# A change to a kernel

A Trainium2 kernel in raw Bass. Each change is traced through the code before it is run; then its result is given, and at the end why.

## The inputs

The reference program's inputs, by name, type and shape:

~~~text
x: float32 [64, 64, 512]
itok_B_0_7: int32 [64]
L0_cond_Wg: float32 [512, 2048]
L0_cond_Wu: float32 [512, 2048]
L0_cond_Wd: float32 [2048, 512]
L0_cond_Ag: float32 [8, 512, 16]
L0_cond_Bg: float32 [8, 16, 2048]
L0_cond_Au: float32 [8, 512, 16]
L0_cond_Bu: float32 [8, 16, 2048]
L0_cond_Ad: float32 [8, 2048, 16]
L0_cond_Bd: float32 [8, 16, 512]
L1_cond_weights: float32 [8, 64, 64]
~~~

## The kernel

This version passes the check below. Parts that the changes do not touch are left out, as marked.

~~~python
from contextlib import ExitStack
import concourse.bass as bass
from concourse import mybir
F32 = mybir.dt.float32
F32R = mybir.dt.float32r
I32 = mybir.dt.int32
ALU = mybir.AluOpType
ACT = mybir.ActivationFunctionType
P = 128
BATCH, SEQ, D, I = 64, 64, 512, 2048
ADAPTERS, RANK = 8, 16
CH = I // P
KT = D // P
GROUPS, GT, HALF = 4, 1024, 512
STEPS = GROUPS * CH
SLOTS = GT // SEQ
QUADS, QS = 4, 4
QT, QR = QS * SEQ, QS * RANK
BLK = 2 * HALF
WB = 2 * P
PIECE = 2
PIECES = CH // PIECE
# ... lines 23 to 26 left out
HD = D // 2
# ... lines 28 to 31 left out
A11, A12, A22, S1, S2, S3, S4 = range(7)
# ... lines 33 to 41 left out
def cond_resid_kernel(nc, x, xg, idx, packed, wd, a_gu, b_thrice, a_d, b_d, w1, slot_mask, tok_mask, eye, out):
    ctx = ExitStack()
    with ctx:
        def sem(name):
            return ctx.enter_context(nc.semaphore(name))
# ... lines 47 to 51 left out
        xo_hi = [at(f"xo_hi{k}", 32768 + k * 8192, [P, BLK], F32R) for k in range(7)]
# ... lines 53 to 55 left out
        w_hi = [at(f"w_hi{i}", 102400 + i * 14336, [P, 7 * WB], F32R) for i in range(2)]
        w_lo = [at(f"w_lo{i}", 102400 + i * 14336 + 7168, [P, 7 * WB], F32R) for i in range(2)]
        p1_s = at("p1_s", 131072, [P, HALF])
        p5_s = at("p5_s", 133120, [P, HALF])
        u2_s = at("u2_s", 135168, [P, HALF])
        v22 = at("v22", 137216, [P, HALF])
        h_f = [at(f"h_f{i}", 139264 + i * KIB4, [P, GT]) for i in range(2)]
        bq = [at(f"bq{i}", 147456 + i * 16384, [P, 2, PARTS, PIECE, WB], F32R) for i in range(2)]
        bq_raw = [at(f"bq_raw{i}", 147456 + i * 16384, [P, 2, PARTS, PIECE, WB]) for i in range(2)]
        bq_high = at("bq_high", 159744, [P, 2, PIECE, WB], F32R)
        t_st = [at(f"t_st{i}", 176128 + i * 12288, [P, 2, PARTS, 2, QT], F32R) for i in range(2)]
        a_raw = [at(f"a_raw{i}", 186368 + i * 12288, [P, QS, KT * 2, RANK]) for i in range(2)]
        a_raw_first = [at(f"a_raw_first{q}", 131072 + q * 2048, [P, QS, KT * 2, RANK]) for q in range(QUADS)]
        aq = [at("aq", 200704, [P, KT * 2, 2, RANK, 2])] + [at(f"aq{q}", 202752 + q * 2048, [P, KT * 2, 2, RANK, 2])
                                                          for q in range(1, QUADS)]
        t_f = at("t_f", 202752, [QR, 2, QT])
        hs1, hs2, hs3 = [at(f"hs{i + 1}", 205312 + i * 2048, [P, HALF]) for i in range(3)]
        tab_bd = at("tab_bd", 188416, [P, D])
        tab_bd_hi = at("tab_bd_hi", 192512, [P, D], F32R)
# ... lines 75 to 90 left out
        xs = [at(f"xs{i}", o, [P, 2, D]) for i, o in enumerate((188416, 139264, 143360))]
        x1_hi = at("x1_hi", 180224, [P, 2, D], F32R)
        x1_lo = at("x1_lo", 184320, [P, 2, D], F32R)
        bd_m = [at(f"bd_m{i}", o, [P, 2, D], F32R) for i, o in enumerate((192512, 135168))]
# ... lines 95 to 104 left out
        ps = [ctx.enter_context(nc.psum_tensor(f"ps{i}", [P, 2 * D], F32)) for i in range(4)]
        RA = [ps[0][:, 0:D], ps[2][:, 0:D]]
        RB = [ps[0][:, D:2 * D], ps[2][:, D:2 * D]]
        RC = [ps[1][:, 0:D], ps[3][:, 0:D]]
        RD = ps[3][:, D:2 * D]
        RT = ps[1][:, D:2 * D]
        T_BANKS = [RT, RA[1], RB[1], RC[1]]
        h_dram = nc.dram_tensor("h_dram", (PAIRS, PRODUCTS, P, KC, P), F32, kind="Internal").ap()
        wd_dram = nc.dram_tensor("wd_dram", (2, P, KC, HD), F32, kind="Internal").ap()
        bd_dram = nc.dram_tensor("bd_dram", (ADAPTERS, 3, RANK, D), F32, kind="Internal").ap()
        w1_dram = nc.dram_tensor("w1_dram", (2, ADAPTERS, SEQ, SEQ), F32, kind="Internal").ap()
        idx_in, const_in = sem("idx_in"), sem("const_in")
        a_in = [sem(f"a_in{q}") for q in range(QUADS)]
        x_in = [sem(f"x_in{k}") for k in range(4)]
        w_in = [sem(f"w_in{i}") for i in range(2)]
        bq_in = [[sem(f"bq_in{pair}{i}") for i in range(2)] for pair in range(2)]
        bq_hi_done, bq_lo_done, bq_rest_done = sem("bq_hi_done"), sem("bq_lo_done"), sem("bq_rest_done")
        h_stored = [sem(f"h_stored{i}") for i in range(PRODUCTS)]
        hs1_done, hs2_done, hs3_done, hs4_done = sem("hs1_done"), sem("hs2_done"), sem("hs3_done"), sem("hs4_done")
        x_added = {k: sem(f"x_added_{n}") for k, n in ((T1, "t1"), (T2, "t2"), (T3, "t3"), (NT4, "nt4"))}
        b12_hi_done, b12_lo_done = sem("b12_hi_done"), sem("b12_lo_done")
        x_hi_done, x_lo_done = sem("x_hi_done"), sem("x_lo_done")
        w_added, w_hi_done, w_lo_done = sem("w_added"), sem("w_hi_done"), sem("w_lo_done")
        a_ordered, t_done, t_masked = sem("a_ordered"), sem("t_done"), sem("t_masked")
        t_hi_done, t_lo_done = sem("t_hi_done"), sem("t_lo_done")
# ... lines 130 to 137 stand in the diff
        wd_in = [sem(f"wd_in{i}") for i in range(PRODUCTS)]
        wd12_in, wdy_in, wd21_early = sem("wd12_in"), sem("wdy_in"), sem("wd21_early")
        t1_done, t3_done, t2_done, n4_done = sem("t1_done"), sem("t3_done"), sem("t2_done"), sem("n4_done")
        wdt3_stored, wdn4_stored = sem("wdt3_stored"), sem("wdn4_stored")
        wd_hi_done, wd_lo_done = sem("wd_hi_done"), sem("wd_lo_done")
        h_in = [sem(f"h_in{i}") for i in range(4)]
        h_hi_done, h_lo_done = sem("h_hi_done"), sem("h_lo_done")
        ad_in = sem("ad_in")
        ad_diff_done, ad_hi_done, ad_lo_done = sem("ad_diff_done"), sem("ad_hi_done"), sem("ad_lo_done")
# ... lines 147 to 165 left out
        y_stored = [sem(f"y_stored{i}") for i in range(3)]
        y_last_stored = sem("y_last_stored")
        def number(eng, b):
            return eng.value_load(idx_i[0:1, b:b + 1], min_val=0, max_val=ADAPTERS - 1)
        def seq_of(p, b):
            g, i = divmod(p, PPG)
            return g * SLOTS + (b // 2) * (SLOTS // 2) + 2 * i + b % 2
        def banks(p):
            a, b = ps[2 * (p % 2)], ps[2 * (p % 2) + 1]
# ... lines 175 to 182 stand in the diff
            g, c = divmod(s, CH)
            return piece_of(g, c // PIECE) * PIECE + c % PIECE
        def fresh(s):
            return s < STEPS and (s < CH or s % CH >= PIECE)
        def load_no(s):
            return s - PIECE * (s // CH)
        block = ctx.enter_context(nc.Block())
        @block.sync
        def _(sp):
# ... lines 192 to 207 left out
            def store_even(s):
                sp.wait_ge(h1_done, s + 1)
                store_op(s, H11, h_f[0], 0)
            def store_odd(s):
                sp.wait_ge(h2_done, s + 1)
                store_op(s, H22, h_f[1], HALF)
                sp.wait_ge(h1_done, s + 1)
                store_op(s, H12, h_f[1], 0)
            slot_numbers = {}
            def gather(n, b):
                g, k = divmod(n, PIECES)
                pair, j = divmod(b, SLOTS // 2)
# ... lines 220 to 223 left out
                for part, lo, end, count in rows:
                    sp.dma_start(bq_raw[n % 2][lo:end:2, pair, part, :, :].rearrange("r k c -> r (k c)"),
                                 b_thrice[piece_of(g, k), bass.ds(slot_numbers[g * SLOTS + b], 1), 0:count]
                                 .rearrange("a r c -> (a r) c")).then_inc(bq_in[pair][n % 2], 16)
            def gather_pair(n, pair):
                if n >= 2:
                    sp.wait_ge(p4_done, 2 * n - 2)
                for b in range(pair * SLOTS // 2, (pair + 1) * SLOTS // 2):
                    gather(n, b)
# ... lines 233 to 241 left out
            def load_wd12():
                sp.wait_ge(x_lo_done, 7 * GROUPS)
                sp.wait_ge(t_lo_done, 2 * QUADS * GROUPS)
# ... lines 245 to 267 left out
            def load_wd21():
                sp.wait_ge(p7_done, STEPS)
# ... lines 270 to 309 left out
                    r = (b % 2) * 3 * RANK
                    sp.dma_start(bd_m[p % 2][r:r + 3 * RANK, b // 2, :].bitcast(F32),
                                 bd_dram[bass.ds(a, 1)].rearrange("a e r d -> (a e r) d")).then_inc(bd_in[p % 2], 16)
            load_w(0)
            sp.dma_start(xst[B11][:, :], xg[0, :, B11]).then_inc(x_in[B11], 16)
            sp.dma_start(xst[B12][:, :], xg[0, :, B12]).then_inc(x_in[B12], 16)
            load_w(1)
            sp.wait_ge(idx_in, 16)
            for b in range(SLOTS):
# ... lines 319 to 331 stand in the diff
                    store_odd(s - 1)
                if 5 <= s % CH < 13 and s // CH + 1 < GROUPS:
                    for b in range(2 * (s % CH - 5), 2 * (s % CH - 4)):
                        b += (s // CH + 1) * SLOTS
                        slot_numbers[b] = number(sp, b)
                if s % CH == 2 and s // CH + 1 < GROUPS:
                    load_x(s // CH + 1)
                if s == STEPS - CH + 1:
                    load_wd11()
# ... lines 341 to 379 left out
        def _(pool):
            def gather_a(g, q):
                if g:
                    pool.wait_ge(a_ordered, g * QUADS + q)
# ... lines 384 to 390 left out
            def order_a(g, q):
                pool.wait_ge(a_in[q], 16 * QS * (g + 1))
                pool.wait_ge(t_done, g * QUADS + q)
# ... lines 394 to 462 left out
            for q in range(QUADS):
# ... lines 464 to 494 left out
        def _(act):
# ... lines 496 to 501 left out
            def hi(dst, src):
                return act.activation(dst, src, ACT.Copy)
            def x_hi(g, k):
# ... lines 505 to 509 left out
                if g == 0 and src == NT4:
                    act.wait_ge(p7_done, 1)
                if g:
                    freed = (p1_done, p5_done, p6_done, p2_done, p7_done, p3_done, p4_done)[k]
                    act.wait_ge(freed, CH * g)
                hi(xo_hi[k][:, :], xst[src][:, :]).then_inc(x_hi_done, 1)
            def w_hi_raw(s):
# ... lines 517 to 519 left out
                hi(w_hi[s % 2][:, 0:3 * WB], raw[s % 2][:, 0:3 * WB]).then_inc(w_hi_done, 1)
            def w_hi_first(part):
                act.wait_ge(w_in[0], 16)
                cols = (slice(0, WB), slice(WB, 3 * WB), slice(3 * WB, 4 * WB))[part]
                hi(w_hi[0][:, cols], raw[0][:, cols]).then_inc(w_hi_done, 1)
            def x_hi_b12():
                act.wait_ge(x_in[B12], 16)
                hi(xo_hi[6][:, :], xst[B12][:, :]).then_inc(b12_hi_done, 1)
            def w_hi_sum(s, half):
                act.wait_ge(w_added, 4 * (load_no(s) - 1) + 3 + half)
                a = half * 2 * WB
                hi(w_hi[s % 2][:, 3 * WB + a:5 * WB + a], wsum[:, a:a + 2 * WB]).then_inc(w_hi_done, 1)
            def order_a_first(q):
                act.wait_ge(a_in[q], 16 * QS)
                for i in range(2):
                    two = 2 * (1 - i if q % 2 == 0 else i)
                    m = hi(aq[q][:, :, i, :, :], a_raw_first[q][:, two:two + 2, :, :].rearrange("p s k r -> p k r s"))
# ... lines 537 to 543 stand in the diff
                hi(bq[n % 2][64:P, pair, 0:PARTS:2, :, :], bq_raw[n % 2][64:P, pair, 0:PARTS:2, :, :]).then_inc(bq_rest_done, 1)
            def t_hi(g, q):
                i = g * QUADS + q
                act.wait_ge(t_masked, i + 1)
                if g == GROUPS - 1 and q == 0:
                    act.wait_ge(tab_stored, 16 * 5)
                if i == 0:
                    act.wait_ge(t_zeroed, 1)
                if i == QUADS:
                    act.wait_ge(eye_done, 1)
                pair, h = divmod(q, 2)
                t, c, side = t_st[g % 2], slice((1 - h) * P, (2 - h) * P), slice(h * P, (h + 1) * P)
# ... lines 556 to 580 stand in the diff
                hi(tab_w1_hi[:, :], tab_w1[:, :]).then_inc(tab_hi_done, 1)
            def wd_hi(op):
                lo_at = WLO if op in AD_SLOTS else HD
                if op == WDT1:
                    act.wait_ge(t1_done, 4)
                    act.wait_ge(wdt3_stored, 32)
                elif op == WDT2:
                    act.wait_ge(t2_done, 4)
                    act.wait_ge(p5_done, STEPS)
# ... lines 590 to 632 left out
                hi(td_hl[:, j, :, 2, :], src).then_inc(td_hi_done[j], 1)
            def td_turn(p, j):
                act.wait_ge(td_turned[j], p + 1)
                if p:
                    act.wait_ge((lora_11_done, lora_22_done)[j], p)
                    if j == 0:
                        act.wait_ge(product_done, PRODUCTS * p)
                ra, rb, rc, rd = banks(p)
                hi(td_t[0:3 * TR, j, :], (rb, rd)[j][0:3 * TR, 3 * P:4 * P]).then_inc(td_t_done[j], 1)
# ... lines 642 to 648 stand in the diff
            def x1_split_hi(p, j):
                if j == 0:
                    act.wait_ge(x11_done, p + 1)
                    act.wait_ge(x12_done, p + 1)
                else:
                    act.wait_ge(u3_added, p + 1)
                    act.wait_ge(x22_done, p + 1)
                if p:
                    act.wait_ge(mixed[j], p)
# ... lines 658 to 674 left out
            bq_hi(0, 0)
            bq_rest(0, 0)
            order_a_first(2)
            t_hi(0, 0)
            w_hi_sum(1, 0)
            t_hi(0, 1)
            order_a_first(3)
            t_hi(0, 2)
            x_first(T3)
            bq_hi(0, 1)
            bq_rest(0, 1)
# ... lines 686 to 692 stand in the diff
            hi(eye_r[:, :], eye_f[:, :]).then_inc(eye_done, 1)
            for s in range(1, STEPS - 1):
                g, c = divmod(s, CH)
                first, last = c == 0 and g > 0, c == CH - 1 and g + 1 < GROUPS
                more = fresh(s + 1)
                if first:
# ... lines 699 to 707 stand in the diff
                if last:
                    x_hi(g + 1, 1)
                if s == 1:
                    keep_u2(s)
                if more:
# ... lines 713 to 723 stand in the diff
                if s == 2 * CH + 2:
                    table_hi()
                silu_1(s)
                if last:
                    x_hi(g + 1, 4)
                    x_hi(g + 1, 5)
                if s == STEPS - 5:
                    wd_hi(WDT1)
                if s == STEPS - 3:
# ... lines 733 to 739 stand in the diff
            keep_u2(s)
            ad_hi(0, 0)
# ... lines 742 to 747 stand in the diff
                p, i = divmod(n, PRODUCTS)
                more = p + 1 < PAIRS
                if i == 0 and p:
                    x1_split_hi(p - 1, 0)
                if n == 0:
                    h_hi(1)
                if n + 2 < PAIRS * PRODUCTS:
                    h_hi(n + 2)
# ... lines 756 to 782 left out
        def _(dve):
# ... lines 784 to 797 left out
            def x_lo(g, k):
                dve.wait_ge(x_hi_done, x_turn(g, k) + 1)
                lo(xo_lo[k][:, :], xst[XOPS[k]][:, :], xo_hi[k][:, :]).then_inc(x_lo_done, 1)
            def w_add(s, k):
# ... lines 802 to 805 left out
                if k == 0:
# ... lines 807 to 809 left out
                    dve.tensor_tensor(w[0], c[3], c[2], ALU.add).then_inc(w_added, 1)
# ... lines 811 to 818 left out
            def w_lo_raw(s):
                dve.wait_ge(w_hi_done, 3 * load_no(s) + 1)
                lo(w_lo[s % 2][:, 0:3 * WB], raw[s % 2][:, 0:3 * WB], w_hi[s % 2][:, 0:3 * WB]).then_inc(w_lo_done, 1)
            def w_lo_first(part):
                dve.wait_ge(w_hi_done, part + 1)
                cols = (slice(0, WB), slice(WB, 3 * WB), slice(3 * WB, 4 * WB))[part]
                lo(w_lo[0][:, cols], raw[0][:, cols], w_hi[0][:, cols]).then_inc(w_lo_done, 1)
            def x_lo_b12():
# ... lines 827 to 844 stand in the diff
                lo(w_lo[s % 2][:, b:b + 2 * WB], wsum[:, a:a + 2 * WB], w_hi[s % 2][:, b:b + 2 * WB])\
                    .then_inc(w_lo_done, 1)
            def t_mask(g, q):
                i = g * QUADS + q
                dve.wait_ge(t_done, i + 1)
                if i:
                    dve.wait_ge(t_lo_done, 2 * i)
                    dve.wait_ge(t_rest_done, i)
                bank = T_BANKS[q] if g == 0 else RT
                for u in range(2):
                    rows = slice(u * QR, (u + 1) * QR)
                    m = dve.tensor_tensor(t_f[:, u, :].rearrange("p (b t) -> p b t", t=SEQ),
                                          bank[rows, 0:QT].rearrange("p (b t) -> p b t", t=SEQ),
                                          smask[rows, q % 2, :].unsqueeze(2).to_broadcast([QR, QS, SEQ]), ALU.mult)
                m.then_inc(t_masked, 1)
            def t_lo(g, q):
                i = g * QUADS + q
                pair, h = divmod(q, 2)
                t, c, side = t_st[g % 2], slice((1 - h) * P, (2 - h) * P), slice(h * P, (h + 1) * P)
                dve.wait_ge(t_hi_done, i + 1)
# ... lines 865 to 883 stand in the diff
                dve.tensor_tensor(u2_s[:, :], RC[s % 2], u2_s[:, :], ALU.add).then_inc(c12_done, 1)
            def make_h2(s):
                if s >= 2 and s % 2:
                    dve.wait_ge(h_stored[H22], 16 * (s // 2))
                    dve.wait_ge(hs1_done, s // 2)
                elif s >= 2:
                    dve.wait_ge(hs1_done, s // 2)
                    dve.wait_ge(hs3_done, s // 2)
                dve.wait_ge(silu2_done, s + 1)
                dve.wait_ge(v22_done, s + 1)
                dve.tensor_tensor(h_f[s % 2][:, HALF:GT], u2_s[:, :], v22[:, :], ALU.mult).then_inc(h2_done, 1)
            def make_h1(s):
# ... lines 896 to 898 left out
                dve.wait_ge(silu1_done, s + 1)
                dve.wait_ge(p4_done, s + 1)
                dve.tensor_tensor(h_f[s % 2][:, 0:HALF], RA[s % 2], p1_s[:, :], ALU.mult).then_inc(h1_done, 1)
            def make_s3(n):
                dve.wait_ge(h1_done, 2 * n + 1)
# ... lines 904 to 907 left out
            def make_s1(n):
# ... lines 909 to 911 left out
                dve.tensor_tensor(hs1[:, :], h_f[0][:, HALF:GT], h_f[1][:, HALF:GT], ALU.add).then_inc(hs1_done, 1)
# ... lines 913 to 917 left out
            def make_s4(n):
                dve.wait_ge(hs2_done, n + 1)
                dve.wait_ge(h1_done, 2 * n + 2)
# ... lines 921 to 962 left out
            def h_lo(n):
                dve.wait_ge(h_hi_done, n + 1)
                if n == 0:
                    dve.wait_ge(bq_lo_done, STEPS)
# ... lines 967 to 993 left out
            def td_add(p, j):
# ... lines 995 to 997 left out
                dve.tensor_tensor(td_f[:, j, :], (rb, rd)[j][:, HD:HD + TR], td_b[:, j, :], ALU.add).then_inc(td_sum[j], 1)
# ... lines 999 to 1009 left out
            def add_p1(p):
# ... lines 1011 to 1013 left out
                dve.tensor_tensor(dst, banks(p)[0][:, 0:HD], dst, ALU.add).then_inc(p1_added, 1)
            def add_p5(p):
                dve.wait_ge(product_done, PRODUCTS * p + HS1 + 1)
                dst = part_of(p, 1, 1)
                dve.tensor_tensor(dst, banks(p)[2][:, 0:HD], dst, ALU.add).then_inc(p5_added, 1)
            def add_u2(p):
                dve.wait_ge(product_done, PRODUCTS * p + HS2 + 1)
                dst = part_of(p, 0, 1)
                dve.tensor_tensor(dst, banks(p)[0][:, 0:HD], dst, ALU.add).then_inc(u2_added, 1)
            def add_p4(p):
                dve.wait_ge(lora_21_done, p + 1)
                dst = part_of(p, 1, 0)
                dve.tensor_tensor(dst, banks(p)[3][:, 0:HD], dst, ALU.add).then_inc(p4_added, 1)
            def add_u3(p):
# ... lines 1028 to 1030 left out
                dve.tensor_tensor(dst, banks(p)[0][:, 0:HD], dst, ALU.add).then_inc(u3_added, 1)
            def make_x11(p):
# ... lines 1033 to 1035 left out
                dve.tensor_tensor(dst, banks(p)[1][:, 0:HD], dst, ALU.add).then_inc(x11_done, 1)
            def make_x12(p):
# ... lines 1038 to 1040 left out
                dve.tensor_tensor(dst, banks(p)[2][:, 0:HD], dst, ALU.add).then_inc(x12_done, 1)
            def make_x22(p):
# ... lines 1043 to 1045 left out
                dve.tensor_tensor(dst, banks(p)[0][:, 0:HD], dst, ALU.add).then_inc(x22_done, 1)
# ... lines 1047 to 1049 left out
            def make_y(p, j):
                dve.wait_ge(mixed[j], p + 1)
                ra, rb, rc, rd = banks(p)
                dve.tensor_tensor(xs[p % 3][:, j, :], (rb, rd)[j], xs[p % 3][:, j, :], ALU.add).then_inc(y_done[j], 1)
            def x_first(op):
                x_lo(0, XOPS.index(op))
            for i in range(2):
                for pair in range(2):
                    m = dve.memset(t_st[i][:, pair, 1, :, :].bitcast(F32), 0.0)
# ... lines 1059 to 1073 left out
            bq_lo(0, 0)
            dve.wait_ge(const_in, 48)
            t_mask(0, 0)
            t_lo(0, 0)
            w_lo_sum(1, 0)
            t_mask(0, 1)
            x_add(0, 0, None)
            t_lo(0, 1)
            t_mask(0, 2)
            t_lo(0, 2)
            x_first(T3)
# ... lines 1085 to 1095 stand in the diff
            for s in range(1, STEPS - 1):
                g, c = divmod(s, CH)
                first, last = c == 0 and g > 0, c == CH - 1 and g + 1 < GROUPS
                more = fresh(s + 1)
                if s > 1:
                    make_h2(s - 1)
                    make_h1(s - 1)
                if first:
                    x_lo(g, 4)
                    x_lo(g, 5)
                    x_lo(g, 6)
                if more:
# ... lines 1108 to 1114 stand in the diff
                elif not last:
                    make_s3(s // 2)
                    if s >= 3:
                        make_s4(s // 2 - 1)
                if more:
                    w_lo_sum(s + 1, 0)
                    w_lo_sum(s + 1, 1)
                if last:
                    for k in range(3):
                        x_lo(g + 1, k)
                if 5 <= c < 9 and g + 1 < GROUPS:
                    t_mask(g + 1, c - 5)
# ... lines 1127 to 1134 stand in the diff
                    table_lo()
                if last:
                    x_lo(g + 1, 3)
                make_c22(s)
                if c == 14 and g + 1 < GROUPS:
                    x_add(g + 1, 3, None)
                make_c12(s)
                if last:
                    make_s3(s // 2)
# ... lines 1144 to 1155 left out
                if STEPS - 5 <= s < STEPS - 1:
                    m = (s - (STEPS - 5)) % 2 * 2
                    for k in (m, m + 1):
                        wd_lo_quarter(WDT1 if s < STEPS - 3 else WD11, k)
            s = STEPS - 1
            make_h2(s - 1)
            make_h1(s - 1)
            make_s3(s // 2)
            make_s4(s // 2 - 1)
# ... lines 1165 to 1174 stand in the diff
            make_c12(s)
            for n in range(PAIRS * PRODUCTS):
                p, i = divmod(n, PRODUCTS)
                more = p + 1 < PAIRS
                if i == 0 and p:
                    make_x12(p - 1)
                    make_x22(p - 1)
                    x1_split_lo(p - 1, 0)
                if i == 1:
# ... lines 1184 to 1244 left out
        def _(pe):
            def prod(bank, s, w, k, start):
                a = w * WB
                for kk in range(2):
                    wc, xc = slice(a + kk * P, a + (kk + 1) * P), slice(kk * HALF, (kk + 1) * HALF)
                    st = w_hi[s % 2][:, wc], w_lo[s % 2][:, wc]
                    mv = xo_hi[k][:, xc], xo_lo[k][:, xc]
                    pe.matmul(bank, st[0], mv[0], start=start and kk == 0, stop=False, skip_group_check=True)
                    pe.matmul(bank, st[0], mv[1], start=False, stop=False, skip_group_check=True)
                    m = pe.matmul(bank, st[1], mv[0], start=False, stop=kk == 1, skip_group_check=True)
                return m
            def lora(bank, s, u, pair, start):
                g, c = divmod(s, CH)
                b = bq[(s // PIECE) % 2]
                for i in range(PARTS):
                    m = pe.matmul(bank[:, i * P:i * P + QT], b[:, pair, i, c % PIECE, u * P:(u + 1) * P],
                                  t_st[g % 2][:, pair, i, u, :], start=start and i == 0, stop=i == PARTS - 1,
                                  skip_group_check=True)
                return m
            def lora_a(g, q):
                i = g * QUADS + q
                pe.wait_ge(a_ordered, i + 1)
                if q == 0:
                    for k in range(4):
                        pe.wait_ge(x_in[k], 16 * (g + 1))
                bank = T_BANKS[q] if g == 0 else RT
                if g:
                    pe.wait_ge(t_masked, i if q else 1)
                a = aq[q if g == 0 else 0]
                n = slice((q % 2) * QT, (q % 2 + 1) * QT)
                for k in range(KT):
# ... lines 1276 to 1281 stand in the diff
            def plain(bank, w, k, start, x_hi_sem, x_lo_sem, x_count, w_count):
                wc = [slice(w * WB + kk * P, w * WB + (kk + 1) * P) for kk in range(2)]
                xc = [slice(kk * HALF, (kk + 1) * HALF) for kk in range(2)]
                pe.wait_ge(w_hi_done, w_count)
                pe.wait_ge(x_hi_sem, x_count)
                for kk in range(2):
                    pe.matmul(bank, w_hi[0][:, wc[kk]], xo_hi[k][:, xc[kk]], start=start and kk == 0, stop=False,
                              skip_group_check=True)
                pe.wait_ge(x_lo_sem, x_count)
                for kk in range(2):
                    pe.matmul(bank, w_hi[0][:, wc[kk]], xo_lo[k][:, xc[kk]], start=False, stop=False, skip_group_check=True)
                pe.wait_ge(w_lo_done, w_count)
                for kk in range(2):
                    m = pe.matmul(bank, w_lo[0][:, wc[kk]], xo_hi[k][:, xc[kk]], start=False, stop=kk == 1,
                                  skip_group_check=True)
                return m
            def step_0():
                a11, a12, a22, a21 = range(4)
                plain(RB[0], a11, 0, True, x_hi_done, x_lo_done, 1, 1).then_inc(p1_done, 1)
                plain(RB[0], a12, 3, False, x_hi_done, x_lo_done, 2, 2).then_inc(p5_done, 1)
                plain(RA[0], a22, 3, True, x_hi_done, x_lo_done, 2, 2).then_inc(p6_done, 1)
                plain(RA[0], a21, 0, False, x_hi_done, x_lo_done, 1, 3)
                lora_a(0, 0)
                plain(RC[0], a11, 6, True, b12_hi_done, b12_lo_done, 1, 1)
                plain(RD, a21, 6, True, b12_hi_done, b12_lo_done, 1, 3).then_inc(p7_done, 1)
                lora_a(0, 1)
                plain(RC[0], a12, 5, False, x_hi_done, x_lo_done, 3, 2)
                lora_a(0, 2)
                plain(RD, a22, 5, False, x_hi_done, x_lo_done, 3, 2)
                lora_a(0, 3)
                pe.wait_ge(bq_lo_done, 1)
                pe.wait_ge(bq_rest_done, 1)
                pe.wait_ge(t_lo_done, 4)
                pe.wait_ge(t_rest_done, 2)
                lora(RB[0], 0, 0, 0, False).then_inc(p2_done, 1)
                lora(RA[0], 0, 1, 0, False).then_inc(p4_done, 1)
                first_product(1)
                pe.wait_ge(bq_lo_done, 2)
                pe.wait_ge(bq_rest_done, 2)
                pe.wait_ge(t_lo_done, 2 * QUADS)
                pe.wait_ge(t_rest_done, QUADS)
                lora(RD, 0, 1, 1, False).then_inc(l22_done, 1)
                lora(RC[0], 0, 0, 1, False).then_inc(p3_done, 1)
            def first_product(s):
# ... lines 1326 to 1331 left out
                if s >= 2:
                    pe.wait_ge(h1_done, s - 1)
                prod(RA[s % 2], s, A11, 0, True).then_inc(p1_done, 1)
            def step(s):
                g, c = divmod(s, CH)
                par = s % 2
                new = c == 0
                n_w = load_no(s)
                if s > 1:
                    first_product(s)
                pe.wait_ge(w_lo_done, 3 * n_w + 2)
                if new:
                    pe.wait_ge(x_lo_done, 7 * g + 2)
# ... lines 1345 to 1372 stand in the diff
                    ready(T3)
# ... lines 1374 to 1389 stand in the diff
                    pe.wait_ge(x_lo_done, 7 * g + 7)
                prod(RA[par], s, A22, 6, False)
                lora(RA[par], s, 1, 0, False).then_inc(p4_done, 1)
                if 4 <= c < 8 and g + 1 < GROUPS:
                    lora_a(g + 1, c - 4)
            def wd_chunk(op, k):
                for w in wd_hl[op]:
                    if k < w.shape[1]:
                        return w[:, k, :]
                    k -= w.shape[1]
            def down(n, k, start):
                p, i = divmod(n, PRODUCTS)
                ra, rb, rc, rd = banks(p)
                bank = {H11: ra, HS1: rc, H22: rd, HS2: ra, H12: rb, HS3: ra, HS4: rc}[i]
# ... lines 1404 to 1406 left out
                pe.matmul(bank[:, 0:width], h_hi, w[:, 0:width], start=start and k == 0, stop=False, skip_group_check=True)
                pe.matmul(bank[:, 0:width], h_hi, w[:, width:2 * width], start=False, stop=False, skip_group_check=True)
                return pe.matmul(bank[:, 0:width], h_lo, w[:, 0:width], start=False, stop=False, skip_group_check=True)
            def turn(p, j):
                pe.wait_ge(td_lo_done[j], p + 1)
                ra, rb, rc, rd = banks(p)
                pe.matmul((rb, rd)[j][0:3 * TR, 3 * P:4 * P], td_hl[:, j, :, :, :].rearrange("p s e r -> p (s e r)"),
                          eye_r[:, :], start=False, stop=False, skip_group_check=True).then_inc(td_turned[j], 1)
            def lora_down(p, j, half, bank):
                pe.wait_ge(td_t_done[j], p + 1)
                pe.wait_ge(bd_in[p % 2], 16 * QS * (p // 2 + 1))
                return pe.matmul(bank[:, 0:HD], td_t[0:3 * TR, j, :], bd_m[p % 2][0:3 * TR, j, half * HD:(half + 1) * HD],
                                 start=False, stop=True, skip_group_check=True)
            def mix_tile(p, j):
# ... lines 1421 to 1423 left out
                bank = (rb, rd)[j]
                pe.matmul(bank, mix_hi[p % 2][:, j, :], x1_hi[:, j, :], start=True, stop=False)
                pe.matmul(bank, mix_lo[p % 2][:, j, :], x1_hi[:, j, :], start=False, stop=False)
                pe.matmul(bank, mix_hi[p % 2][:, j, :], x1_lo[:, j, :], start=False, stop=True).then_inc(mixed[j], 1)
            step_0()
            for s in range(1, STEPS):
                step(s)
            for n in range(PAIRS * PRODUCTS):
                p, i = divmod(n, PRODUCTS)
# ... lines 1433 to 1444 stand in the diff
                        pe.wait_ge(y_done[j], p - 1)
                pe.wait_ge(h_lo_done, n + 1)
                if p == 0:
                    pe.wait_ge(wd_lo_done, WD_ORDER.index(i) + 1)
                if i in AD_SLOTS:
                    pe.wait_ge(ad_lo_done, 4 * p + AD_SLOTS.index(i) + 1)
                if i == HS2:
                    pe.wait_ge(p1_added, p + 1)
# ... lines 1453 to 1478 left out
def kernel(x, itok_B_0_7, L0_cond_Wg, L0_cond_Wu, L0_cond_Wd, L0_cond_Ag, L0_cond_Bg, L0_cond_Au,
# ... lines 1480 to 1484 left out
    xf = np.asarray(x).reshape(BATCH * SEQ, D)
# ... lines 1486 to 1490 left out
    def by_chunk(b):
        return np.asarray(b).reshape(ADAPTERS, RANK, PIECES, PIECE, P)
    arrays = {
        "x": ar(xf.reshape(GROUPS, 2, PPG, P, D).transpose(0, 2, 3, 1, 4).reshape(PAIRS, P, 2, D)),
# ... lines 1495 to 1501 left out
        "b_thrice": ar(np.tile(np.stack([by_chunk(L0_cond_Bg), by_chunk(L0_cond_Bu)], axis=4).transpose(2, 0, 1, 3, 4, 5)
                              .reshape(PIECES, ADAPTERS, RANK, PIECE * WB), (1, 1, 3, 1))),
        "a_d": ar(lora_a(L0_cond_Ad, CH).reshape(P, ADAPTERS, KC, 2, RANK).transpose(1, 0, 3, 2, 4)
                  .reshape(ADAPTERS, P, CH * RANK)),
        "b_d": ar(np.asarray(L0_cond_Bd).reshape(P, D)),
# ... lines 1507 to 1515 left out
    out = nc.dram_tensor("y_out_dram", (PAIRS, P, 2, D), F32, kind="ExternalOutput").ap()
# ... lines 1517 to 1519 left out
    return y.reshape(GROUPS, PPG, P, 2, D).transpose(0, 3, 1, 2, 4).reshape(BATCH, SEQ, D)
~~~

## The check

Each version is built for the chip and then run in the instruction-level simulator with its race detector on. The run must end, and the outputs must be finite and agree with the reference within bounds. A version can fail by a data race, a semaphore race, a deadlock, NaN or inf, wrong values, a read of memory that it has not written, or a refusal by the build. The simulator fills memory that was never written with NaN and refuses most reads of bytes that still belong to an earlier tile. The race detector takes semaphore waits and drains, with what follows from them, as order. Queue order serves between TensorE's matmuls and transposes, except in the row-tile case below; on another engine it does not order a compute instruction's write after an earlier compute instruction's read, whatever the distance. It also counts as data races, when nothing orders them, two engines on one PSUM bank and 32-partition quadrant, reads included; two matmuls from different row tiles of one tiling mode into one bank and quadrant; and two Pool instructions in which different Q7 cores both read or both write the same 16 partitions, the cores being counted from each operand's start partition. A wait on an engine's compute instruction covers its earlier compute instructions. Most reads of SBUF or PSUM bytes last written under another tensor's name are refused, padding included.

## Change 1, to the kernel above

~~~diff
--- before.py
+++ after.py
@@ -130,8 +130,8 @@
         t_zeroed, t_rest_done, eye_done = sem("t_zeroed"), sem("t_rest_done"), sem("eye_done")
         p1_done, p2_done, p3_done, p4_done = sem("p1_done"), sem("p2_done"), sem("p3_done"), sem("p4_done")
         p5_done, p6_done, p7_done, l22_done = sem("p5_done"), sem("p6_done"), sem("p7_done"), sem("l22_done")
-        p1_kept, p5_kept, u2_kept = sem("p1_kept"), sem("p5_kept"), sem("u2_kept")
-        c11_done, u3_done, v22_done, c12_done = sem("c11_done"), sem("u3_done"), sem("v22_done"), sem("c12_done")
+        p1_copied, p5_kept, u2_kept, u3_copied = sem("p1_copied"), sem("p5_kept"), sem("u2_kept"), sem("u3_copied")
+        v22_done, c12_done = sem("v22_done"), sem("c12_done")
         silu1_done, silu2_done = sem("silu1_done"), sem("silu2_done")
         h1_done, h2_done = sem("h1_done"), sem("h2_done")
         tab_in, tab_hi_done, tab_lo_done, tab_stored = sem("tab_in"), sem("tab_hi_done"), sem("tab_lo_done"), sem("tab_stored")
@@ -175,8 +175,6 @@
             return a[:, 0:D], a[:, D:2 * D], b[:, 0:D], b[:, D:2 * D]
         def x_turn(g, k):
             return 7 * g + X_ORDER[g].index(XOPS[k])
-        def bq_turn(n, pair):
-            return 2 * n + (pair if n == 0 else 1 - pair)
         def piece_of(g, k):
             return PIECES - 1 - k if g % 2 else k
         def chunk_of(s):
@@ -319,13 +317,13 @@
                 slot_numbers[b] = number(sp, b)
                 gather(0, b)
             load_w(2)
-            for pair in (1, 0):
+            for pair in (0, 1):
                 gather_pair(1, pair)
             for s in range(1, STEPS):
                 if fresh(s + 2):
                     load_w(s + 2)
                 if s >= 2 and s // 2 + 1 < GROUPS * PIECES:
-                    gather_pair(s // 2 + 1, 1 - s % 2)
+                    gather_pair(s // 2 + 1, s % 2)
                 if s % 2:
                     store_even(s - 1)
                 else:
@@ -537,7 +535,7 @@
                 m.then_inc(a_ordered, 1)
             def bq_hi(n, pair):
                 act.wait_ge(bq_in[pair][n % 2], GATHER * (n // 2 + 1))
-                act.wait_ge(bq_lo_done, bq_turn(n, pair))
+                act.wait_ge(bq_lo_done, 2 * n + pair)
                 hi(bq_high[0:64, :, :, :], bq_raw[n % 2][0:64, pair, 0:PARTS:2, :, :]).then_inc(bq_hi_done, 1)
             def bq_rest(n, pair):
                 hi(bq[n % 2][:, pair, 1, :, :], bq_raw[n % 2][:, pair, 1, :, :])
@@ -556,25 +554,35 @@
                 hi(t[0:64, pair, 2 * h, :, :], t_f[:, :, :]).then_inc(t_hi_done, 1)
                 hi(t[64:96, pair, 2 * h, :, :], t_f[32:64, :, :])
                 hi(t[64 * h:64 * h + 32, pair, 1, :, side], t_f[0:32, :, c]).then_inc(t_rest_done, 1)
-            def keep_p1(s):
+            def copy_p1(s):
                 act.wait_ge(p1_done, s + 1)
-                act.wait_ge(h1_done, s)
-                act.activation(p1_s[:, :], RA[s % 2], ACT.Copy).then_inc(p1_kept, 1)
+                if s >= 2:
+                    act.wait_ge(silu1_done, s - 1)
+                act.activation(RB[s % 2], RA[s % 2], ACT.Copy).then_inc(p1_copied, 1)
             def keep_p5(s):
                 act.wait_ge(p5_done, s + 1)
-                if s >= 2:
-                    act.wait_ge(u3_done, s - 1)
+                act.wait_ge(v22_done, s)
                 act.activation(p5_s[:, :], RC[s % 2], ACT.Copy).then_inc(p5_kept, 1)
+            def copy_u3(s):
+                act.wait_ge(p7_done, s + 1)
+                act.wait_ge(v22_done, s)
+                act.activation(RD, RA[s % 2], ACT.Copy).then_inc(u3_copied, 1)
             def keep_u2(s):
                 act.wait_ge(p6_done, s + 1)
                 act.wait_ge(h2_done, s)
                 act.activation(u2_s[:, :], RA[s % 2], ACT.Copy).then_inc(u2_kept, 1)
             def silu_1(s):
-                act.wait_ge(c11_done, s + 1)
-                act.activation(p1_s[:, :], p1_s[:, :], ACT.Silu).then_inc(silu1_done, 1)
+                act.wait_ge(p2_done, s + 1)
+                if s:
+                    act.wait_ge(h1_done, s)
+                act.activation(p1_s[:, :], RB[s % 2], ACT.Silu).then_inc(silu1_done, 1)
             def silu_2(s):
-                act.wait_ge(c12_done, s + 1)
-                act.activation(u2_s[:, :], u2_s[:, :], ACT.Silu).then_inc(silu2_done, 1)
+                if s == 0:
+                    act.wait_ge(p3_done, 1)
+                    act.activation(u2_s[:, :], RC[0], ACT.Silu).then_inc(silu2_done, 1)
+                else:
+                    act.wait_ge(c12_done, s)
+                    act.activation(u2_s[:, :], u2_s[:, :], ACT.Silu).then_inc(silu2_done, 1)
             def table_hi():
                 act.wait_ge(tab_in, 32)
                 hi(tab_bd_hi[:, :], tab_bd[:, :]).then_inc(tab_hi_done, 1)
@@ -642,7 +650,6 @@
             def clear_mix():
                 act.wait_ge(mix_zero, 1)
                 act.wait_ge(h1_done, STEPS)
-                act.wait_ge(u3_done, STEPS - 1)
                 for i in range(2):
                     hi(mix_hi[i][:, :, :], zeros[:, :, :]).then_inc(mix_clear, 1)
                     hi(mix_lo[i][:, :, :], zeros[:, :, :]).then_inc(mix_clear, 1)
@@ -686,7 +693,7 @@
             t_hi(0, 3)
             w_hi_sum(1, 1)
             silu_1(0)
-            keep_p1(1)
+            copy_p1(1)
             silu_2(0)
             x_first(NT4)
             act.wait_ge(const_in, 48)
@@ -699,9 +706,9 @@
                     x_hi(g, 6)
                 if more:
                     w_hi_raw(s + 1)
+                bq_hi((s + 1) // 2, 1 - s % 2)
                 if s > 1:
-                    keep_p1(s)
-                bq_hi((s + 1) // 2, s % 2)
+                    copy_p1(s)
                 if last:
                     x_hi(g + 1, 0)
                 keep_p5(s)
@@ -713,11 +720,13 @@
                     w_hi_sum(s + 1, 0)
                 if s > 1:
                     keep_u2(s)
-                bq_rest((s + 1) // 2, s % 2)
                 if more:
                     w_hi_sum(s + 1, 1)
                 if last:
                     x_hi(g + 1, 2)
+                bq_rest((s + 1) // 2, 1 - s % 2)
+                copy_u3(s)
+                if last:
                     x_hi(g + 1, 3)
                 if 5 <= c < 9 and g + 1 < GROUPS:
                     t_hi(g + 1, c - 5)
@@ -733,7 +742,7 @@
                     wd_hi(WD11)
                 silu_2(s)
             s = STEPS - 1
-            keep_p1(s)
+            copy_p1(s)
             h_hi(0)
             keep_p5(s)
             wd_hi(WDT2)
@@ -742,6 +751,7 @@
             ad_hi(0, 1)
             wd_hi(WDN4)
             ad_hi(0, 2)
+            copy_u3(s)
             silu_1(s)
             silu_2(s)
             for n in range(PAIRS * PRODUCTS):
@@ -827,18 +837,12 @@
                 dve.wait_ge(b12_hi_done, 1)
                 lo(xo_lo[6][:, :], xst[B12][:, :], xo_hi[6][:, :]).then_inc(b12_lo_done, 1)
             def bq_lo(n, pair):
-                dve.wait_ge(bq_hi_done, bq_turn(n, pair) + 1)
+                dve.wait_ge(bq_hi_done, 2 * n + pair + 1)
                 lo(bq[n % 2][0:64, pair, 0:PARTS:2, :, :], bq_raw[n % 2][0:64, pair, 0:PARTS:2, :, :],
                    bq_high[0:64, :, :, :]).then_inc(bq_lo_done, 1)
-            def keep_c11_first():
-                dve.wait_ge(p2_done, 1)
-                dve.tensor_copy(p1_s[:, :], RB[0]).then_inc(c11_done, 1)
             def keep_c22_first():
                 dve.wait_ge(l22_done, 1)
                 dve.tensor_copy(v22[:, :], RD).then_inc(v22_done, 1)
-            def keep_c12_first():
-                dve.wait_ge(p3_done, 1)
-                dve.tensor_copy(u2_s[:, :], RC[0]).then_inc(c12_done, 1)
             def w_lo_sum(s, half):
                 dve.wait_ge(w_hi_done, 3 * load_no(s) + 2 + half)
                 a, b = half * 2 * WB, 3 * WB + half * 2 * WB
@@ -865,19 +869,11 @@
                 lo(t[96:P, pair, 2 * h, :, :], t_f[32:64, :, :], t[32:64, pair, 2 * h, :, :]).then_inc(t_lo_done, 1)
                 lo(t[64 * h + 32:64 * h + 64, pair, 1, :, side], t_f[0:32, :, c], t[0:32, pair, 2 * h, :, c])\
                     .then_inc(t_lo_done, 1)
-            def make_c11(s):
-                dve.wait_ge(p2_done, s + 1)
-                dve.wait_ge(p1_kept, s)
-                dve.tensor_tensor(p1_s[:, :], RB[s % 2], p1_s[:, :], ALU.add).then_inc(c11_done, 1)
-            def make_u3(s):
-                dve.wait_ge(p7_done, s + 1)
+            def make_c22(s):
+                dve.wait_ge(l22_done, s + 1)
                 dve.wait_ge(p5_kept, s)
                 dve.wait_ge(h2_done, s)
-                dve.tensor_tensor(v22[:, :], RA[s % 2], p5_s[:, :], ALU.add).then_inc(u3_done, 1)
-            def make_c22(s):
-                dve.wait_ge(l22_done, s + 1)
-                dve.wait_ge(u3_done, s)
-                dve.tensor_tensor(v22[:, :], RD, v22[:, :], ALU.add).then_inc(v22_done, 1)
+                dve.tensor_tensor(v22[:, :], RD, p5_s[:, :], ALU.add).then_inc(v22_done, 1)
             def make_c12(s):
                 dve.wait_ge(p3_done, s + 1)
                 dve.wait_ge(u2_kept, s)
@@ -1085,11 +1081,9 @@
             t_mask(0, 3)
             bq_lo(0, 1)
             t_lo(0, 3)
-            keep_c11_first()
             w_lo_sum(1, 1)
             keep_c22_first()
             make_h1(0)
-            keep_c12_first()
             x_add(0, 3, None)
             make_h2(0)
             x_first(NT4)
@@ -1108,7 +1102,7 @@
                     for k in range(4):
                         w_add(s + 1, k)
                     w_lo_raw(s + 1)
-                bq_lo((s + 1) // 2, s % 2)
+                bq_lo((s + 1) // 2, 1 - s % 2)
                 if s % 2 == 0:
                     make_s1(s // 2 - 1)
                     make_s2(s // 2 - 1)
@@ -1127,8 +1121,6 @@
                 if 8 <= c < 15 and g + 1 < GROUPS and c != 11:
                     k = c - 8 if c < 11 else c - 9
                     x_add(g + 1, k // 2 if c < 14 else 2, k % 2)
-                make_u3(s)
-                make_c11(s)
                 if 5 <= c < 9 and g + 1 < GROUPS:
                     t_lo(g + 1, c - 5)
                 if s == 2 * CH + 2:
@@ -1165,10 +1157,8 @@
             h_lo(0)
             make_ad_diff(0)
             wd_lo(WDT2)
-            make_c11(s)
             ad_lo(0, 0)
             ad_lo(0, 1)
-            make_u3(s)
             make_c22(s)
             wd_lo(WDN4)
             ad_lo(0, 2)
@@ -1276,6 +1266,9 @@
                     src = xst[(B11, B12, B21, B22)[2 * (k // 2) + q // 2]][:, (k % 2) * HALF:(k % 2 + 1) * HALF]
                     m = pe.matmul(bank[:, 0:QT], a[:, k * 2:k * 2 + 2, :, :, :].rearrange("p u i r s -> p (u i r s)"),
                                   src[:, n], start=k == 0, stop=k == KT - 1)
+                if i == 2:
+                    m = pe.matmul(bank[:, QT:D], w_hi[0][:, 0:P], xo_hi[0][:, 0:QT], start=False, stop=True,
+                                  skip_group_check=True)
                 m.then_inc(t_done, 1)
             def ready(op):
                 pe.wait_ge(x_lo_done, x_turn(0, XOPS.index(op)) + 1)
@@ -1345,28 +1338,20 @@
                 if s == 1:
                     pe.wait_ge(t_masked, QUADS)
                     ready(T1)
-                if s >= 2:
-                    pe.wait_ge(c12_done, s - 1)
+                if s == 2:
+                    pe.wait_ge(silu2_done, 1)
+                if s >= 3:
+                    pe.wait_ge(c12_done, s - 2)
                 prod(RC[par], s, S1, 1, True).then_inc(p5_done, 1)
-                if s % PIECE == 0:
-                    pe.wait_ge(bq_lo_done, s + 1)
-                    pe.wait_ge(bq_rest_done, s + 1)
-                if new:
-                    pe.wait_ge(t_lo_done, 2 * QUADS * (g + 1))
-                    pe.wait_ge(t_rest_done, QUADS * (g + 1))
-                pe.wait_ge(v22_done, s)
-                lora(RD, s, 1, 1, True).then_inc(l22_done, 1)
-                pe.wait_ge(p1_kept, s)
+                pe.wait_ge(p1_copied, s)
                 if s == 1:
                     ready(T2)
                 if new:
                     pe.wait_ge(x_lo_done, 7 * g + 3)
                 prod(RA[par], s, S2, 2, False).then_inc(p6_done, 1)
-                if s >= 2:
-                    pe.wait_ge(c11_done, s - 1)
                 if new:
                     pe.wait_ge(x_lo_done, 7 * g + 4)
-                prod(RB[par], s, A12, 3, True)
+                prod(RB[par], s, A12, 3, False)
                 pe.wait_ge(u2_kept, s)
                 pe.wait_ge(w_lo_done, 3 * n_w + 3)
                 if s == 1:
@@ -1374,16 +1359,23 @@
                 if new:
                     pe.wait_ge(x_lo_done, 7 * g + 5)
                 prod(RA[par], s, S3, 4, False).then_inc(p7_done, 1)
+                if new:
+                    pe.wait_ge(t_lo_done, 2 * QUADS * (g + 1))
+                    pe.wait_ge(t_rest_done, QUADS * (g + 1))
                 if s % PIECE == 0:
-                    pe.wait_ge(bq_lo_done, s + 2)
-                    pe.wait_ge(bq_rest_done, s + 2)
+                    pe.wait_ge(bq_lo_done, s + 1)
+                    pe.wait_ge(bq_rest_done, s + 1)
                 lora(RB[par], s, 0, 0, False).then_inc(p2_done, 1)
                 pe.wait_ge(p5_kept, s)
                 if new:
                     pe.wait_ge(x_lo_done, 7 * g + 6)
                 prod(RC[par], s, S4, 5, False)
+                if s % PIECE == 0:
+                    pe.wait_ge(bq_lo_done, s + 2)
+                    pe.wait_ge(bq_rest_done, s + 2)
+                pe.wait_ge(u3_copied, s)
+                lora(RD, s, 1, 1, False).then_inc(l22_done, 1)
                 lora(RC[par], s, 0, 1, False).then_inc(p3_done, 1)
-                pe.wait_ge(u3_done, s)
                 if s == 1:
                     ready(NT4)
                 if new:
@@ -1433,12 +1425,12 @@
                 ra, rb, rc, rd = banks(p)
                 if n == 0:
                     pe.wait_ge(h1_done, STEPS - 1)
-                    pe.wait_ge(c11_done, STEPS - 1)
-                    pe.wait_ge(c12_done, STEPS - 1)
+                    pe.wait_ge(silu1_done, STEPS - 1)
+                    pe.wait_ge(c12_done, STEPS - 2)
                 if n == PRODUCTS:
                     pe.wait_ge(h1_done, STEPS)
-                    pe.wait_ge(c11_done, STEPS)
-                    pe.wait_ge(c12_done, STEPS)
+                    pe.wait_ge(silu1_done, STEPS)
+                    pe.wait_ge(c12_done, STEPS - 1)
                     pe.wait_ge(v22_done, STEPS)
                 if p >= 2 and i == 0:
                     for j in range(2):
~~~

### Trace

1. Hunks in order.
   - Semaphores: `p1_kept`, `c11_done`, `u3_done` go; `p1_copied`, `u3_copied` come.
   - `bq_turn` goes. Gathers, `bq_hi`, `bq_rest` and `bq_lo` take pair 0 first.
   - ACT: `copy_p1` writes RB from RA, `copy_u3` writes RD from RA, `silu_1` reads RB, and `silu_2(0)` reads RC[0].
   - `clear_mix` loses a wait. ACT loop and tail are reordered.
   - DVE: `make_c11`, `make_u3` and two first copies go. `make_c22` now adds `p5_s` to RD.
   - PE: `lora_a` gains a matmul at i == 2. RB and RD accumulate with start False, and waits, lora order and the tail waits change.

2. Do the PE products add onto the ACT-written seed? The Trainium skill's PSUM page says ScalarE writes leave `has_written` alone, so every column's bit must already be set.
   - RB[0]: `plain(RB[0], a11, 0, True...)` writes 512 columns on 128 partitions, so all bits are set.
   - RD: `plain(RD, a21, 6, True...)` does the same.
   - RB[1]: its only start is in `lora_a(0, 2)`, which clears the bank and sets columns 0:256. The new matmul writes `bank[:, QT:D]` with start False and 128 stationary columns. Its bits are clear, so it overwrites and sets 256:512.
   - No later start touches RB or RD before the down phase, since `lora_a` for g > 0 uses RT. Seeds at s = 1, 2, 63 are therefore accumulated.

3. The added matmul's reads. `w_hi[0][:, 0:P]` and `xo_hi[0][:, 0:QT]` were waited for by the first `plain` calls. It is F32R on both sides, K = 128, N = 256, in one bank. The rewrite of w_hi[0] at load 2 must already follow `plain(RD, a22, 5...)`, which is issued later than the new matmul. `x_hi(1, 0)` waits p1_done 16. `t_mask(0, 2)` reads only 0:QT and starts after t_done 3, which this last matmul carries.

4. Arithmetic. RB = P1 + A12 product + lora, formerly RB + p1_s. RD = RA at p7 + lora, then v22 = RD + p5_s, the same three terms. c12 is unchanged. At step 0 RB[0], RC[0] and RD hold whole sums, so Silu straight from PSUM is equal. The PSUM outputs of the copies are fp32, which ScalarE may write.

5. RB order. `copy_p1(1)` writes RB[1], which `t_mask(0, 2)` read on DVE. ACT has already passed t_masked 3 and 4 in `t_hi(0, 2)` and `t_hi(0, 3)`. For s = 2 it waits silu1_done 1, so `silu_1(0)` has read RB[0]; for s = 63 it waits 62, meaning `silu_1(61)`. PE then waits `p1_copied, s` before S2 into RA and A12 into RB. The count is s because copies begin at s = 1. `silu_1(s)` waits p2_done s+1, RB's last write of the step.

6. RD order. `copy_u3(s)` waits p7_done s+1, which covers the previous step's lora on PE, and v22_done s, which is `make_c22(s-1)` (s = 1: the first copy). PE waits `u3_copied, s` before lora into RD, so also before A22 is added onto RA. `make_c22` waits l22_done s+1. No two engines meet on that bank.

7. RC order. With the first c12 increment gone, `make_c12(s)` leaves c12_done = s. Step 2 waits silu2_done 1, the reader of RC[0]. Step 3 waits c12_done 1 and step 63 waits 61, each the reader two steps back. Step 1 waits t_masked 4 for RC[1]. `silu_2(s)` waits c12_done s. The counts agree.

8. SBUF scratch.
   - `p1_s` is written by `silu_1(s)` after h1_done s. The first write at s = 0 overlays a_raw_first[0]; p2_done 1 follows PE's waits on a_ordered up to 4, so those reads are finished.
   - `u2_s` at s = 0 closes likewise through p3_done.
   - `p5_s`: `keep_p5(s)` waits v22_done s, its new reader.
   - `v22`: `make_c22` now waits h2_done s.
   - `clear_mix` dropped u3_done. `p5_s` is last read by `make_c22(63)`, printed before the down loop. `make_h1(63)` can only come in that loop, so h1_done 64 covers the read.

9. bq order. ACT at s = 1 takes (1, 0), s = 2 takes (1, 1), s = 61 takes (31, 0), s = 62 takes (31, 1). The `2 * n + pair` waits give 2, 3, 62, 63, matching increments so far. SP gathers (2, 0) at s = 2 and (2, 1) at s = 3, one iteration ahead of use, both after p4_done 2; p4 is the last lora of step 1, so bq[0] is free. Each bq_in reuse follows a p4 that needed both pairs' bq_lo_done, hence the earlier waits. PE at even s waits s+1 before the pair 0 lora and s+2 before pair 1. bq_lo_done ends at 64, which `h_lo` wants.

10. Is there a cycle in the loop? ACT iteration s: `copy_p1` needs first_product(s); `keep_p5` needs S1 and DVE's iteration s-1; `keep_u2` needs S2 and h2_done s, which DVE issues first in iteration s. `copy_u3` needs S3, whose waits are u2_kept and w_lo_done from `w_lo_sum(s+1)`'s predecessors. At s = 15 `x_hi(1, 3)` waits p2_done 16; lora RB needs bq_rest for (7, ·), finished at iterations 13 and 14. DVE's `x_lo(1, 3)` then waits on that, and nothing ACT needs before it lies behind it on DVE. At s = 16 S3 needs x_lo 4, issued near the start of DVE's iteration. No cycle.

11. Start. `silu_1(0)` needs p2, `copy_p1(1)` needs first_product(1), `silu_2(0)` needs p3. p3 needs t_lo 8 and bq_lo 2, which DVE issues before `w_lo_sum(1, 1)`. `keep_c22_first`, `make_h1(0)` and `make_h2(0)` follow in an order ACT feeds.

12. Tail. ACT issues `copy_u3(63)` after `wd_hi(WDN4)` and `ad_hi(0, 2)`; DVE's `make_c22(63)` waits, through l22, for it. If either ACT call waited on p3_done 64 or on DVE work behind `make_c22(63)`, it would hang. Their bodies are left out; the printed DVE order has `make_ad_diff`, `wd_lo(WDT2)` and two `ad_lo` calls ahead of it, so nothing printed closes a cycle.

13. Down phase. Banks of p = 0: h1_done 63, silu1_done 63, c12_done 62 are the step 62 readers. For p = 1: 64, 64, 63 and v22_done 64 are the step 63 readers. These match the new counts.

14. Weighing. No fault was found. The riskiest access is accumulation onto RB[1]'s copied columns 256:512, closed by the `bank[:, QT:D]` matmul at i == 2. What remains is the unseen waits of the tail. The forecast is a pass.

Verdict before the run: it passes the check (chance of passing: 85 in 100).

### Result

The version passed the check. It also gave the right result on a Trainium2 chip.

## Why change 1 passed

A near version failed with a data race:

~~~text
PsumBankConflict: PSUM bank conflict (core 0): DVE READ(ps2) and the earlier PE WRITE(ps2) both use PSUM bank 5, partitions 0-31, and nothing orders them: the earlier instruction is PE instruction #55 and engine DVE is only synchronized with PE instructions through #54.
Prior Instruction I-15774 :  PE Matmult out=[dt.float32@ps2_set+768:[[1024, 128], [1, 256]]] in=[dt.float32r@xo_hi0_57_set:[[1024, 128], [1, 256]], dt.float32r@w_hi0_74_set:[[1792, 128], [1, 128]]] start_tensor_calc=False stop_tensor_calc=True tile_size=(128, 128) tile_position=(0, 0) 
[cut]
~~~

From that version to this one (the hunks that bear on the fault; 12 others are left out):

~~~diff
--- before.py
+++ after.py
@@ -1269,8 +1267,8 @@
                     m = pe.matmul(bank[:, 0:QT], a[:, k * 2:k * 2 + 2, :, :, :].rearrange("p u i r s -> p (u i r s)"),
                                   src[:, n], start=k == 0, stop=k == KT - 1)
+                if i == 2:
+                    m = pe.matmul(bank[:, QT:D], w_hi[0][:, 0:P], xo_hi[0][:, 0:QT], start=False, stop=True,
+                                  skip_group_check=True)
                 m.then_inc(t_done, 1)
-                if i == 2:
-                    pe.matmul(bank[:, QT:D], w_hi[0][:, 0:P], xo_hi[0][:, 0:QT], start=False, stop=True,
-                              skip_group_check=True)
             def ready(op):
                 pe.wait_ge(x_lo_done, x_turn(0, XOPS.index(op)) + 1)
~~~

The fragile place is RB[1]. `copy_p1(1)` seeds all 512 columns from ACT, then `prod(RB[par], s, A12, 3, False)` must add to them. By the Trainium skill's PSUM page, ACT writes leave `has_written` alone, and a matmul without the first flag overwrites where the bit is clear. `lora_a(0, 2)` clears the bank and sets only columns 0:256, so the extra matmul on `bank[:, QT:D]` sets the rest.

That matmul must itself be ordered before DVE's `t_mask(0, 2)`, which reads columns 0:QT of the same bank. Disjoint columns do not help: the page's rule, also the check's, is bank and 32-partition quadrant. Here `m` is rebound to the extra matmul before `m.then_inc(t_done, 1)`, so `t_done` 3 covers it.

The near version incremented `t_done` on the last `k` matmul and issued the extra one afterwards. Its message shows this: PE write #55 at `ps2_set+768` with 256 columns (512 + QT), in bank 5, while DVE is synchronized only through #54. The message does not print the reading instruction; likely it is `t_mask(0, 2)`. The bank rule is the chip's too.

The trace in hindsight. The forecast was right. Steps 2 and 3 decided it: the bits of RB[1], and "which this last matmul carries" for `t_done` 3. Recounted: QT = 256, `silu1_done` 62 at s = 63, `c12_done` 61 at step 63, `bq_lo_done` 64 at the end, down waits 63/63/62 and 64/64/63. Step 3's claim about rewriting `w_hi[0]` rested on the left-out part of `w_hi_raw`. Step 12's tail rested on the left-out bodies of `wd_hi` and `ad_hi`. The pass in the simulator shows no race or hang there in that run, and the chip run gave the right result.

To carry over. When a matmul is added only to set `has_written` bits in a bank that another engine reads, check that the semaphore increment the reader waits for sits on that matmul or a later one, or that PE waits for the read before that matmul, even if the columns are disjoint.
